# A change to a kernel

A Trainium2 kernel in raw Bass. Each change is traced through the code before it is run; then its result is given, and at the end why.

## The inputs

From the reference program:

~~~python
kernel_name = 'mk_flamingo_gated_d1_seqx_r8_34ac9a'
~~~

The reference program's inputs, by name, type and shape:

~~~text
x: float32 [16, 128, 256]
ctx_2048: float32 [16, 128, 256]
g_xattn: float32 [1]
g_ffn: float32 [1]
L0_xattn_ssm_kernel: float32 [16, 256]
L0_xattn_D: float32 [16]
L0_ffn_w_norm: float32 [256]
L0_ffn_w_router: float32 [256, 32]
L0_ffn_w_gate: float32 [32, 256, 176]
L0_ffn_w_up: float32 [32, 256, 176]
L0_ffn_w_down: float32 [32, 176, 256]
L0_ffn_sw_gate: float32 [256, 704]
L0_ffn_sw_up: float32 [256, 704]
L0_ffn_sw_down: float32 [704, 256]
L0_ffn_w_shared_gate: float32 [256, 1]
~~~

## The kernel

This version passes the check below. Parts that the changes do not touch are left out, as marked.

~~~python
from contextlib import ExitStack
import concourse.bass as bass
from concourse import mybir
F32 = mybir.dt.float32
F32R = mybir.dt.float32r
BF16 = mybir.dt.bfloat16
U32 = mybir.dt.uint32
ALU = mybir.AluOpType
ACT = mybir.ActivationFunctionType
AX = mybir.AxisListType
P = 128
B, S, L = 16, 128, 256
HD = 8
H = S // HD
G, GB = 4, 4
NP_ = H // 2
E, K, F = 32, 4, 176
FC = F // 2
CAP = 128
FS = 704
NF = FS // P
FR = FS - NF * P
NJ = NF + 1
UNITS = NJ + GB
ROW = L + E + 1
NR = E + 1
ACCR = B * S + CAP
KPAD = 384
KVR = 8
HPARTS = 4
NPRE, NW, NX, NO = 5, 16, 8, 8
CLOSE, TAIL = 24, 2
FAR = 1.0e6
LN_EPS, RMS_EPS = 1e-5, 1e-6
UNIT_AT = {(1, 6): 0, (1, 7): 1,
           (2, 0): 2, (2, 1): 3, (2, 2): 4, (2, 3): 5, (2, 4): 6, (2, 5): 7, (2, 6): 8, (2, 7): 9,
           (3, 0): 10, (3, 2): 11, (3, 3): 12, (3, 5): 13, (3, 6): 14, (3, 7): 15}
LATE = 16
UNITS_EXPERT = range(31, 40)
def flamingo_block(nc, x, ctx_in, g_xattn, g_ffn, ssm_kernel, ssm_D, w_norm, w_router, w_gate, w_up,
                   w_down, sw_gate, sw_up, sw_down, w_shared_gate, out):
    scratch_k = nc.dram_tensor("taps", [H, KPAD], F32).ap()
    buf = nc.dram_tensor("dispatched", [E * CAP, ROW], F32).ap()
    accs = [nc.dram_tensor(f"expert_sum{i}", [ACCR, L], F32).ap() for i in range(3)]
    with ExitStack() as stack:
        def sb(name, shape, dt=F32):
            return stack.enter_context(nc.sbuf_tensor(name, shape, dt))
        def ps(name, shape):
            return stack.enter_context(nc.psum_tensor(name, shape, F32))
        def sem(name):
            return stack.enter_context(nc.semaphore(name))
        def f32(ap):
            return ap.bitcast(F32)
        def parts(whole, sizes):
            at, got = 0, []
            for n in sizes:
                got.append(whole[:, at:at + n])
                at += n
            return got
        x_sb = sb("x_sb", [P, B, L])
        WGU, WD = 2 * 2 * F, 2 * L
        WSLOT = WGU + WD
        c_sizes = [H * L, 2 * NP_ * 16 * HD, 2 * NP_ * 16 * HD, KVR * 16 * 48, 2 * 16 * HD * HD, 2 * 2 * GB * S, GB * L, GB * L]
        e_sizes = [(NW - NPRE) * WSLOT, NX * ROW, NO * L, 2 * F, 2 * F, 2 * 2 * CAP, 2 * 2 * CAP]
        arena = sb("arena", [P, max(sum(c_sizes), sum(e_sizes))])
        c = parts(arena, c_sizes)
        TT = c[0].rearrange("m (h l) -> m h l", h=H)
        kT = c[1].rearrange("m (g p e i) -> m g p e i", g=2, p=NP_, i=HD)
        qT = c[2].rearrange("l (g p e i) -> l g p e i", g=2, p=NP_, i=HD)
        kv = c[3].rearrange("m (p e n) -> m p e n", p=KVR, n=48)
        Z = c[4].rearrange("l (a e j i) -> l a e j i", a=2, e=16, j=HD)
        oT = c[5].rearrange("l (g e s) -> l g e s", g=2, s=S)
        ctx_st = c[6].rearrange("p (b l) -> p b l", l=L)
        q_st = c[7].rearrange("p (b l) -> p b l", l=L)
        kp = c[4][0:H, 0:KPAD]
        k_raw = c[4][0:H, KPAD:KPAD + L]
        c = parts(arena, e_sizes)
        pre = sb("first_slots", [P, NPRE * WSLOT])
        slots = [pre[:, e * WSLOT:(e + 1) * WSLOT] for e in range(NPRE)]
        slots += [c[0][:, e * WSLOT:(e + 1) * WSLOT] for e in range(NW - NPRE)]
        wgu = [w[:, 0:WGU].rearrange("p (w c f) -> p w c f", w=2, c=2) for w in slots]
        wd = [w[0:FC, WGU:].rearrange("p (c f) -> p c f", c=2) for w in slots]
        xe = c[1].rearrange("p (e r) -> p e r", e=NX)
        ye = c[2].rearrange("p (e l) -> p e l", e=NO)
        sge = c[3].rearrange("p (e f) -> p e f", e=2)
        ae = c[4].rearrange("p (e f) -> p e f", e=2)
        aeT = c[5][0:FC].rearrange("p (e c n) -> p e c n", e=2, c=2)
        xeT = c[6].rearrange("p (e c n) -> p e c n", e=2, c=2)
        s_sizes = [NJ * GB * S, 2 * GB * S, 2 * 2 * GB * S, 2 * 2 * GB * S, 2 * 2 * FS, 2 * 2 * FS]
        with nc.sbuf_tensor("shared", [P, sum(s_sizes)], F32) as shared:
            pass
        LO, HI = 0, 1
        act = sb("act", [P, NJ, GB * S])
        silu_s = sb("silu", [P, 2, GB * S])
        xnT = [sb("xnT_" + n, [P, 2, 2, GB * S], F32R) for n in ("low", "high")]
        swgu = [sb("swgu_" + n, [P, 2, 2 * FS], F32R) for n in ("low", "high")]
        swgu_raw = parts(shared, s_sizes)[4].rearrange("p (c f) -> p c f", c=2)
        sums = [shared[:, i * B * L:(i + 1) * B * L].rearrange("p (i b l) -> p i b l", i=2 * G, b=2) for i in range(3)]
        xnT_f = sb("xnT", [P, 2, GB * S])
        swd = sb("swd", [P, NJ, L])
        wr = sb("wr", [P, 2, NR])
        rows = sb("rows", [P, 2, GB, ROW])
        wsg = sb("wsg", [P, 2])
        wn = sb("wn", [P, 2])
        ident = sb("ident", [P, P])
        tri = sb("tri", [P, P], BF16)
        ones = sb("ones", [P, P], BF16)
        iota_e = sb("iota_e", [P, E])
        slot0 = sb("slot0", [P, E])
        limit = sb("limit", [P, E])
        tok = sb("tok", [P, B])
        d_sb = sb("d_sb", [H, 1])
        gates = sb("gates", [P, 2])
        tg = sb("tg", [P, 2])
        neg_half = sb("neg_half", [P, 2 * GB])
        zrow = sb("zrow", [P, ROW])
        st6 = sb("st6", [P, GB, 6])
        mvq = sb("mvq", [P, GB, 2])
# ... lines 119 to 139 left out
        M = sb("M", [P, GB, E], BF16)
# ... lines 141 to 145 left out
        dsu = sb("dsu", [P, 2, GB * K], U32)
        ide = sb("ide", [P, NO], U32)
        Y = ps("Y", [P, 4, 512])
        pg = ps("pg", [P, 512])
        pu = ps("pu", [P, 512])
        pd = ps("pd", [P, 512])
        pm = ps("pm", [P, 512])
        first_banks = [pg, pu, pd, pm]
        def k_bank(g, b):
            return first_banks[b] if g == 0 else pd[:, 0:2 * P]
        def q_bank(g, b):
            return Y[:, b] if g == 0 else pd[:, 2 * P:4 * P]
        def late_bank(t, half):
            return pd if t == G - 1 and half else pm
        def down_out(b):
            return (pg, pu)[b % 2][:, 0:L]
        def gu_out(e):
            return Y[:, e % 2, 0:2 * F]
        def xt_out(e):
            return Y[:, 2, 0:2 * CAP]
        def at_out(e):
            return pm[0:FC, 0:2 * CAP]
        def y_out(e):
            return (pd[:], Y[:, 3])[e % 2][:, 0:L]
        names = """ker_in k_zero taps_ready taps_out gate_in wr_in wn_in wr_ready sw_in swd_in w_high w_low
            buf_init acc_init z_ready ident_ready consts out_done tanh_done
            stats_ready rq_ready nbq_ready q_ready k_tr q_tr k_evac q_evac kv_ready conv_done y_used o_ready
            oT_done x1_half x1_ready powed nb_ready coef_ready xn_ready base_ready xn_tr xnT_f xnT_high xnT_low
            lg_done topk_ready ix_done exp_done m_ready rank_done rank_used dst_ready rows_ready
            gate_done up_done silu_done act_ready down_done down_used dve pool
            e_tr e_xT e_gu e_silu e_act e_atr e_aT e_y e_yout fin_add""".split()
        s = {n: sem(n) for n in names}
        x_sem = [sem(f"x_in{g}") for g in range(G)]
        ctx_sem = [sem(f"ctx_in{i}") for i in range(GB)]
        disp_sem = [sem(f"dispatched{t}") for t in range(G)]
        hankel_sem = [sem(f"hankel_in{i}") for i in range(HPARTS)]
        gu_sem = [sem(f"gate_up_weights_in{i}") for i in range(NW)]
        wd_sem = [sem(f"down_weights_in{i}") for i in range(NW)]
        xe_sem = [sem(f"xe_in{i}") for i in range(NX)]
        add_sem = [sem(f"added{i}") for i in range(3)]
        fin_sem = [[sem(f"sum{a}_in{i}") for i in range(2 * G)] for a in range(3)]
        def sum_of(e):
            if e < CLOSE:
                return e % 3
            return e % 2 if e < E - TAIL else 0
        def adds_before(e):
            return 16 * sum(sum_of(i) == sum_of(e) for i in range(e))
        def all_added(a):
            return 16 * sum(sum_of(e) == a for e in range(E))
        def load_x(eng, g):
            eng.dma_start(x_sb[:, GB * g:GB * g + GB, :],
                          x[GB * g:GB * g + GB].rearrange("b s l -> s b l")).then_inc(x_sem[g], 16)
        def load_ctx(eng, t):
            eng.dma_start(ctx_st[:, t % GB, :], ctx_in[t]).then_inc(ctx_sem[t % GB], 16)
        block = stack.enter_context(nc.Block())
        @block.sync
        def _(sp):
            sp.dma_start(k_raw, ssm_kernel).then_inc(s["ker_in"], 16)
            sp.dma_start(d_sb[:], ssm_D.rearrange("(h o) -> h o", o=1)).then_inc(s["ker_in"], 16)
            load_x(sp, 1)
            sp.wait_ge(s["taps_ready"], 1)
# ... lines 207 to 213 left out
            def more_ctx(g):
                for t in range(GB * g, GB * g + GB):
                    sp.wait_ge(s["k_tr"], t - GB + 1)
                    load_ctx(sp, t)
# ... lines 218 to 224 left out
            for j, w in enumerate((sw_gate, sw_up)):
                w = w.rearrange("(p c) f -> p c f", c=2)
                rest = 2 * NF * P + j * FR
                sp.dma_start(swgu_raw[:, :, j * NF * P:(j + 1) * NF * P], w[:, :, 0:NF * P]).then_inc(s["sw_in"], 16)
                sp.dma_start(swgu_raw[:, :, rest:rest + FR], w[:, :, NF * P:]).then_inc(s["sw_in"], 16)
            load_x(sp, 3)
            sp.wait_ge(s["z_ready"], 1)
            sp.dma_start(buf.rearrange("(e p) r -> p e r", p=P),
                         zrow[:].rearrange("p (o r) -> p o r", o=1).broadcast_to([P, E, ROW])).then_inc(s["buf_init"], 16)
            more_ctx(2)
            sp.dma_start(swd[:, 0:NF, :], sw_down[0:NF * P, :].rearrange("(j p) l -> p j l", p=P)).then_inc(s["swd_in"], 16)
            sp.dma_start(swd[0:FR, NF, :], sw_down[NF * P:FS, :]).then_inc(s["swd_in"], 16)
            def weights(e):
                w = e % NW
                for j, src in enumerate((w_gate, w_up)):
                    sp.dma_start(wgu[w][:, j], src[e].rearrange("(p c) f -> p c f", c=2)).then_inc(gu_sem[w], 16)
                sp.dma_start(wd[w], w_down[e].rearrange("(p c) f -> p c f", c=2)).then_inc(wd_sem[w], 16)
            for a in accs:
                sp.dma_start(a.rearrange("(n p) l -> p n l", p=P),
                             zrow[:, 0:L].rearrange("p (o r) -> p o r", o=1).broadcast_to([P, ACCR // P, L])).then_inc(s["acc_init"], 16)
            for e in range(NPRE):
                weights(e)
            more_ctx(3)
            sp.wait_ge(s["conv_done"], NP_ * G)
            sp.wait_ge(s["o_ready"], NP_ * G)
            sp.wait_ge(s["oT_done"], 2 * G)
            for e in range(NPRE, NW):
                weights(e)
            def load_xe(e):
                sp.dma_start(xe[:, e % NX, :], buf[e * CAP:(e + 1) * CAP, :]).then_inc(xe_sem[e % NX], 16)
            for t in range(G):
                sp.wait_ge(disp_sem[t], 16 * GB * K)
            for e in range(NX):
                load_xe(e)
            PACE = [e + 3 * e // 4 for e in range(E - NW)]
            for e in range(E):
                for j in range(E - NW):
                    if PACE[j] == e:
                        sp.wait_ge(s["e_y"], e + 1)
                        weights(j + NW)
                if e + NX < E:
                    sp.wait_ge(s["e_yout"], e + 1)
                    load_xe(e + NX)
            def load_sum(a):
                sp.wait_ge(add_sem[a], all_added(a))
                for i in range(2 * G):
                    sp.dma_start(sums[a][:, i], accs[a][i * 2 * P:(i + 1) * 2 * P, :].rearrange("(b p) l -> p b l", p=P)
                                 ).then_inc(fin_sem[a][i], 16)
            sp.wait_ge(s["down_used"], GB * G)
            load_sum(2)
            load_sum(1)
            load_sum(0)
            for i in range(2 * G):
                sp.wait_ge(s["fin_add"], i + 1)
                sp.dma_start(out[2 * i:2 * i + 2].rearrange("b s l -> s b l"), x_sb[:, 2 * i:2 * i + 2, :]).then_inc(s["out_done"], 16)
            sp.wait_ge(s["out_done"], 16 * 2 * G)
        @block.gpsimd
        def _(pool):
            n = [0]
            def link(ins):
                n[0] += 1
                ins.then_inc(s["pool"], 1)
                pool.wait_ge(s["pool"], n[0])
            pool.memset(kp[:, L:KPAD], 0.0).then_inc(s["k_zero"], 1)
            link(pool.memset(ident[:], 0.0))
            pool.affine_select(out=ident[:], in_=ident[:], compare_op=ALU.not_equal, fill=1.0, base=0,
                               pattern=[[-1, P]], channel_multiplier=1).then_inc(s["ident_ready"], 1)
            link(pool.memset(neg_half[:], -0.5))
            last_slot = pool.to_reg(E * CAP - 1)
            last_row = pool.to_reg(ACCR - 1)
            link(pool.memset(zrow[:], 0.0))
            link(pool.iota(ide[:, 0:1], pattern=[[0, 1]], base=B * S, channel_multiplier=1))
            pool.tensor_copy(zrow[:, ROW - 1:ROW], ide[:, 0:1]).then_inc(s["z_ready"], 1)
            def query_pow(g):
                pool.wait_ge(s["stats_ready"], g + 1)
                pool.tensor_tensor(rq[:], vq[:], neg_half[:, 0:GB], ALU.pow).then_inc(s["rq_ready"], 1)
            def products(g, p):
                pool.wait_ge(s["k_evac"], GB * (g + 1))
                if g:
                    pool.wait_ge(s["conv_done"], NP_ * (g - 1) + p + 1)
                k = kT[:, g % 2, p]
                o = kv[:, p % KVR].rearrange("m e (a r t) -> m e a r t", a=3, r=4)
                for blk, (lo, hi) in enumerate(((0, 0), (0, 4), (4, 4))):
                    i0 = k[:, :, lo:lo + 4].rearrange("m e (r t) -> m e r t", t=1).broadcast_to([P, 16, 4, 4])
                    i1 = k[:, :, hi:hi + 4].rearrange("m e (t r) -> m e t r", t=1).broadcast_to([P, 16, 4, 4])
                    ins = pool.tensor_tensor(o[:, :, blk], i0, i1, ALU.mult)
                ins.then_inc(s["kv_ready"], 1)
            def send(t, i):
                if i == 0:
                    pool.wait_ge(s["buf_init"], 16)
                    pool.wait_ge(s["dst_ready"], t + 1)
                    pool.wait_ge(s["rows_ready"], t + 1)
                    pool.wait_ge(s["xn_ready"], t + 1)
                for j in range(2 * i, 2 * i + 2):
                    pool.indirect_dma_start(buf, bass.IndirectOffsetOnAxis(ap=dsu[:, t % 2, j:j + 1], axis=0),
                                            rows[:, t % 2, j // K, :], None, bounds_check=last_slot, oob_is_err=False
                                            ).then_inc(disp_sem[t], 16)
            def token_pow(t):
                pool.wait_ge(s["x1_ready"], t + 1)
                pool.tensor_tensor(rs[:].rearrange("p a b -> p (a b)"), vs[:].rearrange("p a b -> p (a b)"), neg_half[:],
                                   ALU.pow).then_inc(s["powed"], 1)
            def xn_low(t, c):
                pool.wait_ge(s["xnT_high"], 2 * t + c + 1)
                pool.tensor_tensor(xnT[LO][:, t % 2, c], xnT_f[:, c], f32(xnT[HI][:, t % 2, c]), ALU.subtract
                                   ).then_inc(s["xnT_low"], 1)
# ... lines 330 to 345 left out
            for c in range(2):
                pool.wait_ge(s["w_high"], c + 1)
                pool.tensor_tensor(swgu[LO][:, c], swgu_raw[:, c], f32(swgu[HI][:, c]), ALU.subtract).then_inc(s["w_low"], 1)
            query_pow(2)
            for p in range(4):
                products(1, p)
            for g in range(1, G):
                t = g - 1
                for p in range(NP_):
                    if g >= 2 and p < 7:
                        send(t - 1, p + 1)
                    if p < 4:
# ... lines 358 to 360 left out
                    if p == 1:
                        token_pow(t)
                    if p == 3 and g + 2 < G:
                        query_pow(g + 2)
                    if p in (4, 5):
                        xn_low(t, p - 4)
                    if p == 7:
                        send(t, 0)
            for i in range(1, 5):
                send(G - 2, i)
            token_pow(G - 1)
            for i in range(5, 8):
                send(G - 2, i)
            for c in range(2):
                xn_low(G - 1, c)
            for i in range(8):
                send(G - 1, i)
            pool.wait_ge(s["acc_init"], 48)
            for e in range(E):
                a = sum_of(e)
                pool.wait_ge(s["e_yout"], e + 1)
                if adds_before(e):
                    pool.wait_ge(add_sem[a], adds_before(e))
                pool.indirect_dma_start(accs[a], bass.IndirectOffsetOnAxis(ap=ide[:, e % NO:e % NO + 1], axis=0),
                                        ye[:, e % NO, :], None, compute_op=ALU.add, bounds_check=last_row
                                        ).then_inc(add_sem[a], 16)
        @block.scalar
        def _(act_e):
            load_x(act_e, 0)
            for b in range(GB):
                load_ctx(act_e, b)
            def k_evac(g, b):
                act_e.wait_ge(s["k_tr"] if g == 0 else s["q_tr"], GB * g + b + 1)
                if g >= 2:
                    act_e.wait_ge(s["kv_ready"], NP_ * (g - 1))
                act_e.activation(kT[:, g % 2].rearrange("m p (c b h) i -> m c p b (h i)", c=2, b=GB)[:, :, :, b],
                                 k_bank(g, b)[:, 0:2 * P].rearrange("m (c p r) -> m c p r", c=2, p=NP_), ACT.Copy
                                 ).then_inc(s["k_evac"], 1)
            def q_evac(g, b):
                act_e.wait_ge(s["q_tr"], GB * g + b + 1)
                if g >= 2:
                    act_e.wait_ge(s["y_used"], NP_ * (g - 1))
                act_e.activation(qT[:, g % 2].rearrange("m p (h c b) i -> m c (p h) b i", c=2, b=GB)[:, :, :, b],
                                 q_bank(g, b)[:, 0:2 * P].rearrange("m (c h i) -> m c h i", c=2, i=HD), ACT.Copy
                                 ).then_inc(s["q_evac"], 1)
            def query(g, b):
                act_e.wait_ge(s["nbq_ready"], g)
                act_e.wait_ge(s["q_tr"], GB * (g - 1) + b + 1)
                act_e.activation(q_st[:, b].rearrange("p (c l) -> p c l", c=2)[:, :, ::-1],
                                 x_sb[:, GB * g + b].rearrange("p (c l) -> p c l", c=2), ACT.Identity,
                                 bias=nbq[:, g % 2, b:b + 1], scale=rqs[:, g % 2, b:b + 1]).then_inc(s["q_ready"], 1)
            def silu(n):
                gs, j = n // UNITS, n % UNITS
                if j >= NJ:
                    return
                k = NJ * gs + j
                act_e.wait_ge(s["gate_done"], k + 1)
                if k >= 2:
                    act_e.wait_ge(s["act_ready"], k - 1)
                if j < NF:
                    ins = act_e.activation(silu_s[:, k % 2], pg[:], ACT.Silu)
                else:
                    ins = act_e.activation(silu_s[P - FR:P, k % 2], pg[0:FR, :], ACT.Silu)
                ins.then_inc(s["silu_done"], 1)
            def token_rows(t):
                act_e.wait_ge(s["nb_ready"], t + 1)
                if t >= 2:
                    act_e.wait_ge(disp_sem[t - 2], 16 * GB * K)
                for b in range(GB):
                    ins = act_e.activation(rows[:, t % 2, b, 0:L], x_sb[:, GB * t + b], ACT.Identity,
                                           bias=nb1[:, b:b + 1], scale=rs[:, 1, b:b + 1])
                ins.then_inc(s["xn_ready"], 1)
            def xn_evac(t, c):
                act_e.wait_ge(s["xn_tr"], 2 * t + c + 1)
                if t:
                    act_e.wait_ge(s["lg_done"], t)
                    act_e.wait_ge(s["xnT_low"], 2 * t)
                act_e.activation(xnT_f[:, c], late_bank(t, c)[:], ACT.Copy, scale=wn[:, c:c + 1]).then_inc(s["xnT_f"], 1)
            def xn_high(t, c):
                act_e.wait_ge(s["xnT_f"], 2 * t + c + 1)
                if t >= 2:
                    act_e.wait_ge(s["gate_done"], NJ * (t - 1))
                act_e.activation(xnT[HI][:, t % 2, c], xnT_f[:, c], ACT.Copy).then_inc(s["xnT_high"], 1)
            def exps(t):
                act_e.wait_ge(s["topk_ready"], t + 1)
                for b in range(GB):
                    act_e.activation(ex[:, b, :], lg[:, b, 0:E], ACT.Exp, bias=nmx[:, b:b + 1], accum_out=esum[:, b:b + 1])
                act_e.activation(ez[:], lg[:, :, E], ACT.Exp, scale=-1.0).then_inc(s["exp_done"], 1)
            def base_rows(t):
                act_e.wait_ge(s["coef_ready"], t + 1)
                act_e.wait_ge(s["xn_ready"], t + 1)
                for b in range(GB):
                    xb = x_sb[:, GB * t + b]
                    ins = act_e.activation(xb, xb, ACT.Identity, bias=bb[:, b:b + 1], scale=ba[:, b:b + 1])
                ins.then_inc(s["base_ready"], 1)
# ... lines 456 to 461 left out
            act_e.wait_ge(s["wr_in"], 32)
            act_e.activation(wr[:, :, E], wsg[:], ACT.Copy).then_inc(s["wr_ready"], 1)
            act_e.wait_ge(s["wn_in"], 16)
            for b in range(GB):
# ... lines 466 to 470 left out
            for c in range(2):
                act_e.activation(swgu[HI][:, c], swgu_raw[:, c], ACT.Copy).then_inc(s["w_high"], 1)
            query(2, 0)
            for g in range(1, G):
# ... lines 475 to 506 left out
            for n in range(LATE + 5, UNITS_EXPERT[0]):
                silu(n)
            def e_xT(e):
                act_e.wait_ge(s["e_tr"], e + 1)
                if e >= 2:
                    act_e.wait_ge(s["e_gu"], e - 1)
                for c in range(2):
                    ins = act_e.activation(xeT[:, e % 2, c, :], xt_out(e)[:, c * P:(c + 1) * P], ACT.Copy, scale=wn[:, c:c + 1])
                ins.then_inc(s["e_xT"], 1)
            def e_silu(e):
                act_e.wait_ge(s["e_gu"], e + 1)
                if e >= 2:
                    act_e.wait_ge(s["e_act"], e - 1)
                act_e.activation(sge[:, e % 2, :], gu_out(e)[:, 0:F], ACT.Silu).then_inc(s["e_silu"], 1)
            e_xT(0)
            e_xT(1)
            for e in range(E):
                e_silu(e)
                if e + 2 < E:
                    e_xT(e + 2)
                if 1 <= e <= len(UNITS_EXPERT):
                    silu(UNITS_EXPERT[e - 1])
        @block.vector
        def _(dve):
            n = [0]
            def mark(ins):
                n[0] += 1
                ins.then_inc(s["dve"], 1)
                return n[0]
            def after(k):
                dve.wait_ge(s["dve"], k)
            def link(ins):
                after(mark(ins))
            def x_tile(g, b):
                return x_sb[:, GB * g + b]
            dve.wait_ge(s["ker_in"], 32)
            link(dve.tensor_copy(kp[:, 0:L], k_raw[:, ::-1]))
            dve.wait_ge(s["k_zero"], 1)
            dve.tensor_tensor(kp[:, L - 1:L], kp[:, L - 1:L], d_sb[:], ALU.add).then_inc(s["taps_ready"], 1)
            def q_stats(g):
                dve.wait_ge(x_sem[g], 16)
                for b in range(GB):
                    ins = dve.bn_stats(st6[:, b, :], x_tile(g, b))
                link(ins)
                for b in range(GB):
                    ins = dve.bn_aggr(mvq[:, b, :], st6[:, b, :])
                link(ins)
                if g:
                    dve.wait_ge(s["rq_ready"], g)
                dve.tensor_scalar(vq[:], mvq[:, :, 1], LN_EPS, None, ALU.add).then_inc(s["stats_ready"], 1)
            def q_coef(g):
                dve.wait_ge(s["rq_ready"], g + 1)
                if g >= 3:
                    dve.wait_ge(s["q_ready"], GB * (g - 1))
                dve.tensor_copy(rqs[:, g % 2], rq[:])
                dve.scalar_tensor_tensor(out=nbq[:, g % 2], in0=mvq[:, :, 0], scalar=-1.0, in1=rq[:], op0=ALU.mult, op1=ALU.mult
                                         ).then_inc(s["nbq_ready"], 1)
            q_stats(0)
            dve.wait_ge(s["rq_ready"], 1)
            for b in range(GB):
                dve.tensor_scalar(q_st[:, b].rearrange("p (c l) -> p c l", c=2)[:, :, ::-1],
                                  x_tile(0, b).rearrange("p (c l) -> p c l", c=2), mvq[:, b, 0:1], rq[:, b:b + 1],
                                  ALU.subtract, ALU.mult).then_inc(s["q_ready"], 1)
            q_stats(1)
            def mult(g, p):
# ... lines 572 to 587 left out
            def reduce(g, p):
                k = NP_ * g + p
                dve.wait_ge(s["y_used"], k + 1)
                if g >= 2:
                    dve.wait_ge(s["oT_done"], 2 * (g - 1))
                dve.tensor_reduce(oT[:, g % 2, :, 2 * HD * p:2 * HD * (p + 1)].rearrange("l e (a j) -> l a e j", a=2),
                                  Z[:, p % 2].rearrange("l (a e) j t -> l a e j t", a=2), AX.X, ALU.add).then_inc(s["o_ready"], 1)
            def use(n):
                gs, j = n // UNITS, n % UNITS
                k = NJ * gs + j
                if j < NJ:
                    dve.wait_ge(s["silu_done"], k + 1)
                    if j < NF:
                        dve.wait_ge(s["up_done"], NF * gs + j + 1)
                        ins = dve.tensor_tensor(act[:, j, :], silu_s[:, k % 2], pu[:], ALU.mult)
                    else:
                        ins = dve.tensor_tensor(act[0:FR, j, :], silu_s[P - FR:P, k % 2], pg[P - FR:P, :], ALU.mult)
                    ins.then_inc(s["act_ready"], 1)
                else:
                    b = j - NJ
                    dve.wait_ge(s["down_done"], GB * gs + b + 1)
                    dve.wait_ge(s["base_ready"], gs + 1)
                    dve.scalar_tensor_tensor(out=x_tile(gs, b), in0=down_out(b), scalar=sgf[:, gs, b:b + 1], in1=x_tile(gs, b),
                                             op0=ALU.mult, op1=ALU.add).then_inc(s["down_used"], 1)
            x1_mark, sgf_mark = {}, {}
            def x1(t, half):
                dve.wait_ge(s["oT_done"], 2 * t + half + 1)
                if t == 0 and half == 0:
                    dve.wait_ge(s["tanh_done"], 1)
                o = late_bank(t, half)[:].rearrange("p (b c l) -> p b c l", b=2, c=2)
                for i in range(2):
                    xt = x_tile(t, 2 * half + i).rearrange("p (c l) -> p c l", c=2)
                    ins = dve.scalar_tensor_tensor(out=xt, in0=o[:, i, :, ::-1], scalar=tg[:, 0:1], in1=xt,
                                                   op0=ALU.mult, op1=ALU.add)
                ins.then_inc(s["x1_half"], 1)
            def token_stats(t):
                dve.wait_ge(s["x1_half"], 2 * t + 2)
                for b in range(GB):
                    ins = dve.bn_stats(sx6[:, b, :], x_tile(t, b))
                x1_mark[t] = mark(ins)
            def token_vars(t):
# ... lines 629 to 636 left out
                dve.tensor_scalar(vs[:, 1], mv[:, :, 1], 1.0 + RMS_EPS, RMS_EPS * LN_EPS, ALU.mult, ALU.add)
                dve.tensor_scalar(vs[:, 0], mv[:, :, 1], LN_EPS, None, ALU.add).then_inc(s["x1_ready"], 1)
            def token_shift(t):
                dve.wait_ge(s["powed"], t + 1)
                if t:
                    dve.wait_ge(s["xn_ready"], t)
                dve.scalar_tensor_tensor(out=nb1[:], in0=mv[:, :, 0], scalar=-1.0, in1=rs[:, 1], op0=ALU.mult, op1=ALU.mult
                                         ).then_inc(s["nb_ready"], 1)
            def token_coef(t):
                if t:
                    dve.wait_ge(s["base_ready"], t)
                link(dve.tensor_scalar(ba[:], rs[:, 0], tg[:, 1:2], None, ALU.mult))
                link(dve.scalar_tensor_tensor(out=bb[:], in0=mv[:, :, 0], scalar=-1.0, in1=ba[:], op0=ALU.mult, op1=ALU.mult))
                dve.tensor_scalar(ba[:], ba[:], 1.0, None, ALU.add).then_inc(s["coef_ready"], 1)
            def top(t):
                dve.wait_ge(s["lg_done"], t + 1)
                if t:
                    dve.wait_ge(s["exp_done"], t)
                link(dve.tensor_copy(lg[:], pm[:, 0:GB * NR].rearrange("p (b n) -> p b n", b=GB)))
                for b in range(GB):
                    ins = dve.max(mx[:, b, :], lg[:, b, 0:E])
                link(ins)
                dve.tensor_scalar(nmx[:], mx[:, :, 0], -1.0, None, ALU.mult).then_inc(s["topk_ready"], 1)
            def top_index(t):
                for b in range(GB):
                    ins = dve.max_index(ix[:, b, :], mx[:, b, :], lg[:, b, 0:E])
                ins.then_inc(s["ix_done"], 1)
                dve.wait_ge(s["ix_done"], t + 1)
                link(dve.tensor_copy(ixf[:], ix[:]))
                link(dve.tensor_tensor(oh[:], iota_e[:].rearrange("p (a b e) -> p a b e", a=1, b=1).broadcast_to([P, GB, K, E]),
                                       ixf[:, :, 0:K].rearrange("p b (k e) -> p b k e", e=1).broadcast_to([P, GB, K, E]),
                                       ALU.is_equal))
            def top_masks(t):
                if t:
                    dve.wait_ge(s["rank_done"], t)
                with nc.allow_low_precision(reason="sums of zeros and at most one 1"):
                    dve.tensor_reduce(M[:], oh[:].rearrange("p b k e -> p b e k"), AX.X, ALU.add).then_inc(s["m_ready"], 1)
            def token_gates(t):
                dve.wait_ge(s["exp_done"], t + 1)
# ... lines 676 to 690 left out
            def token_slots(t):
# ... lines 692 to 694 left out
                link(dve.tensor_tensor(ge[:], rk[:], limit[:].rearrange("p (b e) -> p b e", b=1).broadcast_to([P, GB, E]), ALU.is_ge))
                dve.tensor_tensor(carry[:], carry[:], pm[:, GB * E:(GB + 1) * E], ALU.add).then_inc(s["rank_used"], 1)
                link(dve.scalar_tensor_tensor(out=rk[:], in0=ge[:], scalar=FAR, in1=rk[:], op0=ALU.mult, op1=ALU.add))
                link(dve.tensor_tensor(pk[:], oh[:], rk[:].rearrange("p b (k e) -> p b k e", k=1).broadcast_to([P, GB, K, E]), ALU.mult))
# ... lines 699 to 759 left out
            for k in range(LATE + 4, UNITS_EXPERT[0]):
                use(k)
            def e_act(e):
                dve.wait_ge(s["e_silu"], e + 1)
                if e >= 2:
                    dve.wait_ge(s["e_atr"], e - 1)
                dve.tensor_tensor(ae[:, e % 2, :], sge[:, e % 2, :], gu_out(e)[:, F:2 * F], ALU.mult).then_inc(s["e_act"], 1)
            def e_aT(e):
                dve.wait_ge(s["e_atr"], e + 1)
                if e >= 2:
                    dve.wait_ge(s["e_y"], e - 1)
                dve.tensor_copy(aeT[:, e % 2], at_out(e).rearrange("f (c n) -> f c n", c=2)).then_inc(s["e_aT"], 1)
            def e_yout(e):
                if e >= NO:
                    dve.wait_ge(add_sem[sum_of(e - NO)], adds_before(e - NO) + 16)
                dve.wait_ge(s["e_y"], e + 1)
                dve.tensor_copy(ide[:, e % NO:e % NO + 1], xe[:, e % NX, ROW - 1:ROW])
                dve.tensor_scalar(ye[:, e % NO, :], y_out(e), xe[:, e % NX, L + e:L + e + 1], None, ALU.mult
                                  ).then_inc(s["e_yout"], 1)
            e_act(0)
            e_act(1)
            e_aT(0)
            for e in range(E):
                if e + 2 < E:
                    e_act(e + 2)
                if e + 1 < E:
                    e_aT(e + 1)
                e_yout(e)
                if e < len(UNITS_EXPERT):
                    use(UNITS_EXPERT[e])
            def add_sum(a, i):
                dve.wait_ge(fin_sem[a][i], 16)
                xs = x_sb[:, 2 * i:2 * i + 2, :]
                return dve.tensor_tensor(xs, xs, sums[a][:, i], ALU.add)
            for a in (2, 1):
                for i in range(2 * G):
                    ins = add_sum(a, i)
                link(ins)
            for i in range(2 * G):
                add_sum(0, i).then_inc(s["fin_add"], 1)
        @block.tensor
        def _(pe):
            def k_tr(g, b):
                pe.wait_ge(ctx_sem[b], 16 * (g + 1))
                if g:
                    pe.wait_ge(s["q_evac"], GB * g + b)
                for c in range(2):
                    ins = pe.transpose(k_bank(g, b)[:, c * P:(c + 1) * P], ctx_st[:, b, c * P:(c + 1) * P], ident[:])
                ins.then_inc(s["k_tr"], 1)
            def q_tr(g, b):
                pe.wait_ge(s["q_ready"], GB * g + b + 1)
                for c in range(2):
                    ins = pe.transpose(q_bank(g, b)[:, c * P:(c + 1) * P], q_st[:, b, c * P:(c + 1) * P], ident[:])
                ins.then_inc(s["q_tr"], 1)
            def conv(g, p):
                k = NP_ * g + p
                pe.wait_ge(s["kv_ready"], k + 1)
                if k >= 2:
                    pe.wait_ge(s["y_used"], k - 1)
                else:
                    pe.wait_ge(s["q_evac"], 2 * k + 2)
                for hh in range(2):
                    h = 2 * p + hh
                    if g == 0 and h % (H // HPARTS) == 0:
                        pe.wait_ge(hankel_sem[h // (H // HPARTS)], 16)
                    yv = Y[:, 2 * (p % 2) + hh, :].rearrange("l (c b n) -> l c b n", c=2, b=GB)[:, :, :, 0:48]
                    kvv = kv[:, p % KVR].rearrange("m (c b h) n -> m c b h n", c=2, b=GB)[:, :, :, hh]
                    pe.matmul(yv[:, 0], TT[:, h, P:L], kvv[:, 0], start=True, stop=True)
                    pe.matmul(yv[:, 1], TT[:, h, 0:P], kvv[:, 0], start=True, stop=False)
                    ins = pe.matmul(yv[:, 1], TT[:, h, P:L], kvv[:, 1], start=False, stop=True)
                ins.then_inc(s["conv_done"], 1)
            PARTS = ((HI, HI), (HI, LO), (LO, HI))
            def split_product(out_, gs, col):
                n = len(PARTS) * 2
                for k in range(n):
                    c = k // len(PARTS)
                    a, b = PARTS[k % len(PARTS)]
                    ins = pe.matmul(out_, swgu[a][:, c, col:col + P], xnT[b][:, gs % 2, c, :], start=(k == 0), stop=(k == n - 1))
                return ins
            def gate(gs, j):
                k = NJ * gs + j
                if j == 0:
                    pe.wait_ge(s["w_low"], 2)
                    pe.wait_ge(s["xnT_low"], 2 * gs + 2)
                    if gs:
                        pe.wait_ge(s["down_used"], GB * gs)
                if k:
                    pe.wait_ge(s["silu_done"], k)
                split_product(pg[:], gs, j * P if j < NF else 2 * NF * P).then_inc(s["gate_done"], 1)
            def up(gs, j):
                k = NJ * gs + j
                if j < NF:
                    if k:
                        pe.wait_ge(s["act_ready"], k)
                    split_product(pu[:], gs, (NF + j) * P).then_inc(s["up_done"], 1)
            def down(gs, b):
                if b == 0:
                    pe.wait_ge(s["swd_in"], 32)
                    pe.wait_ge(s["act_ready"], NJ * gs + NJ)
                if b >= 2:
                    pe.wait_ge(s["down_used"], GB * gs + b - 1)
                for j in range(NJ):
                    w = min(P, FS - j * P)
                    ins = pe.matmul(down_out(b), act[0:w, j, b * S:(b + 1) * S], swd[0:w, j, :], start=(j == 0), stop=(j == NJ - 1))
                ins.then_inc(s["down_done"], 1)
            def unit(n):
                gs, j = n // UNITS, n % UNITS
                if j < NJ:
                    gate(gs, j)
                    up(gs, j)
                else:
                    down(gs, j - NJ)
# ... lines 872 to 882 left out
            def xn_transposes(t, c):
                pe.wait_ge(s["xn_ready"], t + 1)
                if c and late_bank(t, c) is pm:
                    pe.wait_ge(s["xnT_f"], 2 * t + 1)
                for b in range(GB):
                    ins = pe.transpose(late_bank(t, c)[:, b * S:(b + 1) * S], rows[:, t % 2, b, c:L:2], ident[:])
                ins.then_inc(s["xn_tr"], 1)
            def logits(t):
                pe.wait_ge(s["wr_ready"], 1)
                pe.wait_ge(s["xnT_f"], 2 * t + 2)
                for b in range(GB):
                    for c in range(2):
                        ins = pe.matmul(pm[:, b * NR:(b + 1) * NR], xnT_f[:, c, b * S:(b + 1) * S], wr[:, c, :],
                                        start=(c == 0), stop=(c == 1))
                ins.then_inc(s["lg_done"], 1)
# ... lines 898 to 958 left out
            def x_tr(e):
                pe.wait_ge(xe_sem[e % NX], 16 * (e // NX) + 16)
                if e == 0:
                    pe.wait_ge(s["y_used"], NP_ * G)
                if e:
                    pe.wait_ge(s["e_xT"], e)
                for c in range(2):
                    ins = pe.transpose(xt_out(e)[:, c * P:(c + 1) * P], xe[:, e % NX, c:L:2], ident[:])
                ins.then_inc(s["e_tr"], 1)
            def gate_up_e(e):
                pe.wait_ge(gu_sem[e % NW], 32 * (e // NW) + 32)
                pe.wait_ge(s["e_xT"], e + 1)
                if e >= 2:
                    pe.wait_ge(s["e_act"], e - 1)
                for c in range(2):
                    ins = pe.matmul(gu_out(e), xeT[:, e % 2, c, :], wgu[e % NW][:, :, c, :], start=(c == 0), stop=(c == 1))
                ins.then_inc(s["e_gu"], 1)
            def a_tr(e):
                pe.wait_ge(s["e_act"], e + 1)
                if e == 0:
                    pe.wait_ge(s["rank_used"], G)
                else:
                    pe.wait_ge(s["e_aT"], e)
                for c in range(2):
                    ins = pe.transpose(at_out(e)[:, c * CAP:(c + 1) * CAP], ae[:, e % 2, c:F:2], ident[:])
                ins.then_inc(s["e_atr"], 1)
            def down_e(e):
                pe.wait_ge(wd_sem[e % NW], 16 * (e // NW) + 16)
                pe.wait_ge(s["e_aT"], e + 1)
                if e >= 2:
                    pe.wait_ge(s["e_yout"], e - 1)
                for c in range(2):
                    ins = pe.matmul(y_out(e), aeT[:, e % 2, c, :], wd[e % NW][:, c, :], start=(c == 0), stop=(c == 1))
                ins.then_inc(s["e_y"], 1)
            x_tr(0)
            x_tr(1)
            gate_up_e(0)
            x_tr(2)
            gate_up_e(1)
            a_tr(0)
            for e in range(E):
                if e + 3 < E:
                    x_tr(e + 3)
                if e + 2 < E:
                    gate_up_e(e + 2)
                if e + 1 < E:
                    a_tr(e + 1)
                down_e(e)
                if e < len(UNITS_EXPERT):
                    unit(UNITS_EXPERT[e])
_INS = ['x', 'ctx_2048', 'g_xattn', 'g_ffn', 'L0_xattn_ssm_kernel', 'L0_xattn_D', 'L0_ffn_w_norm', 'L0_ffn_w_router',
        'L0_ffn_w_gate', 'L0_ffn_w_up', 'L0_ffn_w_down', 'L0_ffn_sw_gate', 'L0_ffn_sw_up', 'L0_ffn_sw_down',
        'L0_ffn_w_shared_gate']
def kernel(**inputs):
    import numpy as _np
    import concourse.bacc as _bacc
    from concourse import mybir as _mybir
    from concourse.bass_utils import run_bass_kernel_spmd as _run
    nc = _bacc.Bacc("TRN2", target_bir_lowering=False, num_devices=1)
    arrays, args = {}, []
    for name in _INS:
        a = _np.ascontiguousarray(inputs[name])
        arrays[f"in_{name}_dram"] = a
        args.append(nc.dram_tensor(f"in_{name}_dram", a.shape, _mybir.dt.from_np(a.dtype), kind="ExternalInput").ap())
    args.append(nc.dram_tensor("out_0_dram", (B, S, L), F32, kind="ExternalOutput").ap())
    flamingo_block(nc, *args)
    r = _run(nc, [arrays], core_ids=[0])
    return r.results[0]["out_0_dram"]
~~~

## The check

Each version is built for the chip and then run in the instruction-level simulator with its race detector on. The run must end, and the outputs must be finite and agree with the reference within bounds. A version can fail by a data race, a semaphore race, a deadlock, NaN or inf, wrong values, a read of memory that it has not written, or a refusal by the build. The simulator fills memory that was never written with NaN and refuses most reads of bytes that still belong to an earlier tile.

## Change 1, to the kernel above

~~~diff
--- before.py
+++ after.py
@@ -29,7 +29,10 @@
 KVR = 8
 HPARTS = 4
 NPRE, NW, NX, NO = 5, 16, 8, 8
-CLOSE, TAIL = 24, 2
+CLOSE, OWN = 24, 4
+ADDED = E - OWN
+OHN = 512
+ONEHOT_AT = 23
 FAR = 1.0e6
 LN_EPS, RMS_EPS = 1e-5, 1e-6
 UNIT_AT = {(1, 6): 0, (1, 7): 1,
@@ -61,8 +64,12 @@
         WGU, WD = 2 * 2 * F, 2 * L
         WSLOT = WGU + WD
         c_sizes = [H * L, 2 * NP_ * 16 * HD, 2 * NP_ * 16 * HD, KVR * 16 * 48, 2 * 16 * HD * HD, 2 * 2 * GB * S, GB * L, GB * L]
-        e_sizes = [(NW - NPRE) * WSLOT, NX * ROW, NO * L, 2 * F, 2 * F, 2 * 2 * CAP, 2 * 2 * CAP]
-        arena = sb("arena", [P, max(sum(c_sizes), sum(e_sizes))])
+        e_sizes = [(NW - NPRE) * WSLOT, NX * ROW, NO * L, 2 * F, 2 * F, 2 * 2 * CAP, 2 * 2 * CAP, OHN]
+        n_arena = max(sum(c_sizes), sum(e_sizes))
+        with nc.sbuf_tensor("arena", [P, n_arena], F32) as arena:
+            pass
+        onehot = sb("onehot", [P, OWN, B * S], F32R)
+        sb("arena_rest", [P, n_arena - OWN * B * S])
         c = parts(arena, c_sizes)
         TT = c[0].rearrange("m (h l) -> m h l", h=H)
         kT = c[1].rearrange("m (g p e i) -> m g p e i", g=2, p=NP_, i=HD)
@@ -86,17 +93,20 @@
         ae = c[4].rearrange("p (e f) -> p e f", e=2)
         aeT = c[5][0:FC].rearrange("p (e c n) -> p e c n", e=2, c=2)
         xeT = c[6].rearrange("p (e c n) -> p e c n", e=2, c=2)
-        s_sizes = [NJ * GB * S, 2 * GB * S, 2 * 2 * GB * S, 2 * 2 * GB * S, 2 * 2 * FS, 2 * 2 * FS]
+        iota_t = c[7]
+        NY = OWN * L
+        s_sizes = [2 * 2 * FS, 2 * 2 * FS, NJ * GB * S, 2 * GB * S, 2 * 2 * GB * S, 2 * 2 * GB * S, 2 * GB * S]
         with nc.sbuf_tensor("shared", [P, sum(s_sizes)], F32) as shared:
             pass
         LO, HI = 0, 1
+        swgu = [sb("swgu_" + n, [P, 2, 2 * FS], F32R) for n in ("low", "high")]
         act = sb("act", [P, NJ, GB * S])
         silu_s = sb("silu", [P, 2, GB * S])
         xnT = [sb("xnT_" + n, [P, 2, 2, GB * S], F32R) for n in ("low", "high")]
-        swgu = [sb("swgu_" + n, [P, 2, 2 * FS], F32R) for n in ("low", "high")]
-        swgu_raw = parts(shared, s_sizes)[4].rearrange("p (c f) -> p c f", c=2)
-        sums = [shared[:, i * B * L:(i + 1) * B * L].rearrange("p (i b l) -> p i b l", i=2 * G, b=2) for i in range(3)]
         xnT_f = sb("xnT", [P, 2, GB * S])
+        swgu_raw = parts(shared, s_sizes)[0].rearrange("p (c f) -> p c f", c=2)
+        y_split = [swgu[LO].rearrange("p c f -> p (c f)")[:, i * NY:(i + 1) * NY].rearrange("p (e l) -> p e l", l=L) for i in range(2)]
+        sums = [shared[:, 2 * NY + i * B * L:2 * NY + (i + 1) * B * L].rearrange("p (b l) -> p b l", l=L) for i in range(3)]
         swd = sb("swd", [P, NJ, L])
         wr = sb("wr", [P, 2, NR])
         rows = sb("rows", [P, 2, GB, ROW])
@@ -159,6 +169,8 @@
             return pd if t == G - 1 and half else pm
         def down_out(b):
             return (pg, pu)[b % 2][:, 0:L]
+        def own_out(i):
+            return (pg, pu, Y[:, 2], Y[:, 0], Y[:, 1], pm, pd, Y[:, 3])[i][:, 0:2 * L]
         def gu_out(e):
             return Y[:, e % 2, 0:2 * F]
         def xt_out(e):
@@ -173,7 +185,7 @@
             oT_done x1_half x1_ready powed nb_ready coef_ready xn_ready base_ready xn_tr xnT_f xnT_high xnT_low
             lg_done topk_ready ix_done exp_done m_ready rank_done rank_used dst_ready rows_ready
             gate_done up_done silu_done act_ready down_done down_used dve pool
-            e_tr e_xT e_gu e_silu e_act e_atr e_aT e_y e_yout fin_add""".split()
+            e_tr e_xT e_gu e_silu e_act e_atr e_aT e_y e_yout iota_ready onehot_done y_high y_low own_done fin_add""".split()
         s = {n: sem(n) for n in names}
         x_sem = [sem(f"x_in{g}") for g in range(G)]
         ctx_sem = [sem(f"ctx_in{i}") for i in range(GB)]
@@ -182,16 +194,18 @@
         gu_sem = [sem(f"gate_up_weights_in{i}") for i in range(NW)]
         wd_sem = [sem(f"down_weights_in{i}") for i in range(NW)]
         xe_sem = [sem(f"xe_in{i}") for i in range(NX)]
+        sum2_added = sem("sum2_added")
         add_sem = [sem(f"added{i}") for i in range(3)]
-        fin_sem = [[sem(f"sum{a}_in{i}") for i in range(2 * G)] for a in range(3)]
+        FINE = (2, 2, 1)
+        fin_sem = [[sem(f"sum{a}_in{i}") for i in range(FINE[a] * G)] for a in range(3)]
         def sum_of(e):
             if e < CLOSE:
                 return e % 3
-            return e % 2 if e < E - TAIL else 0
+            return e % 2
         def adds_before(e):
             return 16 * sum(sum_of(i) == sum_of(e) for i in range(e))
         def all_added(a):
-            return 16 * sum(sum_of(e) == a for e in range(E))
+            return 16 * sum(sum_of(e) == a for e in range(ADDED))
         def load_x(eng, g):
             eng.dma_start(x_sb[:, GB * g:GB * g + GB, :],
                           x[GB * g:GB * g + GB].rearrange("b s l -> s b l")).then_inc(x_sem[g], 16)
@@ -267,16 +281,15 @@
                     load_xe(e + NX)
             def load_sum(a):
                 sp.wait_ge(add_sem[a], all_added(a))
-                for i in range(2 * G):
-                    sp.dma_start(sums[a][:, i], accs[a][i * 2 * P:(i + 1) * 2 * P, :].rearrange("(b p) l -> p b l", p=P)
+                n = FINE[a] * G
+                rows_ = B * S // n
+                for i in range(n):
+                    sp.dma_start(sums[a][:, i * B // n:(i + 1) * B // n], accs[a][i * rows_:(i + 1) * rows_, :].rearrange("(b p) l -> p b l", p=P)
                                  ).then_inc(fin_sem[a][i], 16)
             sp.wait_ge(s["down_used"], GB * G)
             load_sum(2)
+            load_sum(0)
             load_sum(1)
-            load_sum(0)
-            for i in range(2 * G):
-                sp.wait_ge(s["fin_add"], i + 1)
-                sp.dma_start(out[2 * i:2 * i + 2].rearrange("b s l -> s b l"), x_sb[:, 2 * i:2 * i + 2, :]).then_inc(s["out_done"], 16)
             sp.wait_ge(s["out_done"], 16 * 2 * G)
         @block.gpsimd
         def _(pool):
@@ -375,8 +388,10 @@
                 xn_low(G - 1, c)
             for i in range(8):
                 send(G - 1, i)
+            pool.iota(iota_t, pattern=[[1, OHN]], base=0, channel_multiplier=0, allow_small_or_imprecise_dtypes=True
+                      ).then_inc(s["iota_ready"], 1)
             pool.wait_ge(s["acc_init"], 48)
-            for e in range(E):
+            for e in range(ADDED):
                 a = sum_of(e)
                 pool.wait_ge(s["e_yout"], e + 1)
                 if adds_before(e):
@@ -384,6 +399,10 @@
                 pool.indirect_dma_start(accs[a], bass.IndirectOffsetOnAxis(ap=ide[:, e % NO:e % NO + 1], axis=0),
                                         ye[:, e % NO, :], None, compute_op=ALU.add, bounds_check=last_row
                                         ).then_inc(add_sem[a], 16)
+            for i in range(2 * G):
+                pool.wait_ge(fin_sem[2][i // 2], 16)
+                xs = x_sb[:, 2 * i:2 * i + 2, :]
+                pool.tensor_tensor(xs, xs, sums[2][:, 2 * i:2 * i + 2], ALU.add).then_inc(sum2_added, 1)
         @block.scalar
         def _(act_e):
             load_x(act_e, 0)
@@ -518,6 +537,9 @@
                 if e >= 2:
                     act_e.wait_ge(s["e_act"], e - 1)
                 act_e.activation(sge[:, e % 2, :], gu_out(e)[:, 0:F], ACT.Silu).then_inc(s["e_silu"], 1)
+            def y_high(e):
+                act_e.wait_ge(s["e_yout"], e + 1)
+                act_e.activation(y_split[HI][:, e - ADDED], ye[:, e % NO, :], ACT.Copy).then_inc(s["y_high"], 1)
             e_xT(0)
             e_xT(1)
             for e in range(E):
@@ -526,6 +548,12 @@
                     e_xT(e + 2)
                 if 1 <= e <= len(UNITS_EXPERT):
                     silu(UNITS_EXPERT[e - 1])
+                if e > ADDED:
+                    y_high(e - 1)
+            y_high(E - 1)
+            for i in range(2 * G):
+                act_e.wait_ge(s["fin_add"], i + 1)
+                act_e.dma_start(out[2 * i:2 * i + 2].rearrange("b s l -> s b l"), x_sb[:, 2 * i:2 * i + 2, :]).then_inc(s["out_done"], 16)
         @block.vector
         def _(dve):
             n = [0]
@@ -773,9 +801,23 @@
                 if e >= NO:
                     dve.wait_ge(add_sem[sum_of(e - NO)], adds_before(e - NO) + 16)
                 dve.wait_ge(s["e_y"], e + 1)
-                dve.tensor_copy(ide[:, e % NO:e % NO + 1], xe[:, e % NX, ROW - 1:ROW])
+                if e < ADDED:
+                    dve.tensor_copy(ide[:, e % NO:e % NO + 1], xe[:, e % NX, ROW - 1:ROW])
                 dve.tensor_scalar(ye[:, e % NO, :], y_out(e), xe[:, e % NX, L + e:L + e + 1], None, ALU.mult
                                   ).then_inc(s["e_yout"], 1)
+            def onehot_part(i, k):
+                if i == 0 and k == 0:
+                    dve.wait_ge(s["iota_ready"], 1)
+                if k == 0:
+                    dve.wait_ge(s["e_y"], ONEHOT_AT + 2 * i)
+                ins = dve.tensor_scalar(onehot[:, i, k * OHN:(k + 1) * OHN], iota_t, xe[:, (ADDED + i) % NX, ROW - 1:ROW], -1.0 * k * OHN,
+                                        ALU.subtract, ALU.is_equal)
+                if k == 3:
+                    ins.then_inc(s["onehot_done"], 1)
+            def y_low(e):
+                dve.wait_ge(s["y_high"], e - ADDED + 1)
+                dve.tensor_tensor(y_split[LO][:, e - ADDED], ye[:, e % NO, :], f32(y_split[HI][:, e - ADDED]), ALU.subtract
+                                  ).then_inc(s["y_low"], 1)
             e_act(0)
             e_act(1)
             e_aT(0)
@@ -787,16 +829,31 @@
                 e_yout(e)
                 if e < len(UNITS_EXPERT):
                     use(UNITS_EXPERT[e])
+                for k in range(4 * OWN):
+                    if ONEHOT_AT + k // 2 == e:
+                        onehot_part(k // 4, k % 4)
+                if e > ADDED:
+                    y_low(e - 1)
+            y_low(E - 1)
             def add_sum(a, i):
                 dve.wait_ge(fin_sem[a][i], 16)
                 xs = x_sb[:, 2 * i:2 * i + 2, :]
-                return dve.tensor_tensor(xs, xs, sums[a][:, i], ALU.add)
-            for a in (2, 1):
-                for i in range(2 * G):
-                    ins = add_sum(a, i)
-                link(ins)
+                return dve.tensor_tensor(xs, xs, sums[a][:, 2 * i:2 * i + 2], ALU.add)
+            def add_own(i):
+                dve.wait_ge(s["own_done"], i + 1)
+                after(sum1_mark[i])
+                xs = x_sb[:, 2 * i:2 * i + 2, :]
+                dve.tensor_tensor(xs, xs, own_out(i).rearrange("p (b l) -> p b l", b=2), ALU.add).then_inc(s["fin_add"], 1)
+            sum1_mark = {}
             for i in range(2 * G):
-                add_sum(0, i).then_inc(s["fin_add"], 1)
+                dve.wait_ge(sum2_added, i + 1)
+                k = mark(add_sum(0, i))
+            after(k)
+            for i in range(2 * G):
+                sum1_mark[i] = mark(add_sum(1, i))
+                if i:
+                    add_own(i - 1)
+            add_own(2 * G - 1)
         @block.tensor
         def _(pe):
             def k_tr(g, b):
@@ -1006,6 +1063,19 @@
                 down_e(e)
                 if e < len(UNITS_EXPERT):
                     unit(UNITS_EXPERT[e])
+            pe.wait_ge(s["down_used"], GB * G)
+            pe.wait_ge(s["onehot_done"], OWN)
+            for i in range(2 * G):
+                for b in range(2):
+                    for e in range(OWN):
+                        if i == 0 and b == 0:
+                            pe.wait_ge(s["y_low"], e + 1)
+                        if i == 2 and b == 0 and e == 0:
+                            pe.wait_ge(s["e_aT"], E)
+                        for part in (HI, LO):
+                            ins = pe.matmul(own_out(i)[:, b * L:(b + 1) * L], onehot[:, e, (2 * i + b) * S:(2 * i + b + 1) * S],
+                                            y_split[part][:, e], start=(e == 0 and part == HI), stop=(e == OWN - 1 and part == LO))
+                ins.then_inc(s["own_done"], 1)
 _INS = ['x', 'ctx_2048', 'g_xattn', 'g_ffn', 'L0_xattn_ssm_kernel', 'L0_xattn_D', 'L0_ffn_w_norm', 'L0_ffn_w_router',
         'L0_ffn_w_gate', 'L0_ffn_w_up', 'L0_ffn_w_down', 'L0_ffn_sw_gate', 'L0_ffn_sw_up', 'L0_ffn_sw_down',
         'L0_ffn_w_shared_gate']
~~~

### Trace

1. Hunks, in order.
- Constants: `TAIL` goes; `OWN=4`, `ADDED=28`, `OHN=512`, `ONEHOT_AT=23` come.
- Arena: becomes a freed allocation, with `onehot` [P,4,2048] F32R and `arena_rest` over the same bytes. `e_sizes` gains `iota_t` (512 words).
- `shared`: reordered. `swgu` moves to the front and `xnT_f` is counted inside. `y_split` lies over `swgu[LO]`; `sums` starts at word 2048.
- `own_out`: one of 8 banks per output pair.
- Semaphores: `iota_ready onehot_done y_high y_low own_done sum2_added`; `fin_sem` has 8, 8 and 4 entries.
- `sum_of`, `all_added`: 28 scattered experts.
- SP: `load_sum` in pieces, order 2, 0, 1; output stores move to ACT.
- Pool: iota, 28 adds, then adds of sum 2 into `x_sb`.
- ACT: `y_high` and the output stores.
- DVE: `ide` copy only for e<28; `onehot_part`, `y_low`, new final sums.
- PE: the one-hot matmuls into `own_out`.

2. Sizes. WSLOT = 704+512 = 1216. `e_sizes` = 13376+2312+2048+352+352+512+512+512 = 19976. `c_sizes` = 4096+2048+2048+6144+2048+2048+1024+1024 = 20480, still the maximum, so the arena does not grow; `onehot` (8192) plus the rest (12288) covers it exactly. `shared` = 2816+2816+3072+1024+2048+2048+1024 = 14848 words; the tensors behind it are `swgu`, `act`, `silu`, `xnT` and `xnT_f`, in that order and of those sizes. The last sum ends at 2048+3·4096 = 14336, inside.

3. Does `onehot` overwrite weights in use? Words 0..8191 are local slots 0..6, thus slots 5..11, which hold experts 21..27 in the second round. Row i=0 covers words 0..2047: slots 5 and 6, experts 21 and 22. `dve.wait_ge(s["e_y"], ONEHOT_AT + 2 * i)` gives 23, so `down_e(22)` is finished, and its gate/up matmul came earlier on PE. Row 1 covers slots 6..8 (up to expert 24) and waits for 25. Row 2 covers slots 8..10 (expert 26) and waits for 27. Row 3 covers slots 10 and 11 (expert 27) and waits for 29. No later `weights` call refills them, as the last expert in each slot is the one waited for. The write side is covered.

4. The read side of the same instruction: `xe[:, (ADDED + i) % NX, ROW - 1:ROW]`, i.e. slots 4, 5, 6, 7 holding experts 28..31. The writer is the DMA `load_xe(e)`, which increments `xe_sem[e % NX]`. For expert 28, SP issues it at e=20 after `sp.wait_ge(s["e_yout"], e + 1)`, value 21. The only wait on `xe_sem` is in `x_tr`: `pe.wait_ge(xe_sem[e % NX], 16 * (e // NX) + 16)`, 64 for expert 28. Question: has DVE learned, through PE, that this load landed?

5. The loop at e=23. `ONEHOT_AT + k // 2 == e` selects k=0,1, so `onehot_part(0,0)` and `(0,1)`. Before them DVE ran `e_act(25)` (e_silu ≥ 26), `e_aT(24)` (e_atr ≥ 25) and `e_yout(23)` (e_y ≥ 24). On PE, iteration 23 is `x_tr(26)`, `gate_up_e(25)`, `a_tr(24)`, `down_e(23)`. Thus e_y = 24 covers `x_tr` only up to 26. On ACT, `e_silu(25)` follows `e_xT(26)`, which needs e_tr ≥ 27: again expert 26. `x_tr(28)` comes at PE iteration 25. The `add_sem` wait in `e_yout(23)` concerns expert 15, and `iota_ready` comes from Pool ahead of its adds. None carries `xe_sem[4]` at 64.

6. Could an earlier completion on SP's queue stand in? Experts 26 and 28 use different DMAs and semaphores. The Trainium skill's DMA page says completion is not FIFO per issuing engine, and that dependent accesses need the completion semaphore. SP's issue of load 28 depends on `e_yout` ≥ 21, which DVE itself gave, but this orders the load after DVE's earlier reads, not before the new one. The read and the DMA write of slot 4 are therefore unordered.

7. The other rows. At e=24, k=2,3 (still row 0): PE iteration 24 reaches `x_tr(27)`, so expert 28 is still uncovered. At e=25, row 1 reads expert 29; e_y ≥ 26 covers `x_tr(28)` only: uncovered. At e=26, `x_tr(29)` is covered. At e=27, row 2 reads expert 30, and e_y ≥ 28 follows `x_tr(30)`: ordered. At e=29, row 3 reads expert 31, and `x_tr(31)` ran in iteration 28: ordered. So rows 0 and 1 lack an order, whatever the timings.

8. Operand legality and arithmetic of `onehot_part`: a [P,1] pointer scalar and an immediate; iota − row equals −512k where row = iota+512k, so column k·512+iota is marked. Empty slots carry rows ≥ 2048 and match nothing. Fine once the row word has arrived.

9. `iota_t` lies over old `q_st`, whose last reader is `q_tr` of g=3. Pool issues the iota after `xn_low(3, 1)`, whose `xnT_high` wait depends on the fourth group's transposes on PE, far after `q_tr`. DVE waits on `iota_ready`.

10. `y_split`: 2·1024 words inside the 2816 of `swgu[LO]`. ACT writes from e_yout ≥ 29, while the last gate units ran by expert 8. `y_low` waits on `y_high`, which follows `e_yout`, so its `ye` read is ordered. PE waits `y_low` ≥ e+1 on the first pair for all four, which implies `y_high`.

11. PSUM banks: `pg`/`pu` guarded by `down_used` 16; `Y[:,2]`, `Y[:,0]`, `Y[:,1]`, `pm` by e_aT = 32, which follows `e_act(31)`, `e_silu(31)` and `e_xT(31)`; `pd` and `Y[:,3]` by `y_low` = 4, following `e_yout(31)`. Each half of a bank closes its group before the other opens with `start`, so clearing the bits does no harm.

12. Final sums: Pool adds sum 2 after `fin_sem[2][i // 2]`; DVE adds sum 0 after `sum2_added`, `after(k)`, then sum 1, and `add_own` waits `sum1_mark[i]`. ACT stores after `fin_add`. SP waits for all 128 of `out_done`. Add counts over 28 experts agree between `all_added` and Pool's loop. No deadlock appears.

13. Weighing: all else traced closes. The unsynchronised read of `xe` slots 4 and 5 against `load_xe(28)` and `load_xe(29)` exists on every schedule as a missing order; a stale row number is only a possible consequence. The forecast is that the race detector reports the DVE read in `onehot_part` against the DMA write of `xe`.

Verdict before the run: it fails with a data race (chance of passing: 7 in 100).

### Result

The version failed with a data race.

~~~text
RaceCondition: Single-core race (core 0)
READ(arena) without proper synchronization with prior op WRITE(arena) that updates xe_in4 to 64, but this READ only waited on xe_in4 >= 48. The prior op is SDMA packets on HWDGE queue of SP (qSPDynamicHW) engines 0,1,2,3,4,5,6,7,8,9,10,11,12,13,14,15 (#149 on engine 0).
Prior Instruction I-256 :  SP DMACopy wait:S[e_yout]>=21 out=[dt.float32@arena_set+14532:[[20480, 128], [1, 289]]] in=[dt.float32@dispatched_set+1035776:[[289, 128], [1, 289]]] queue=qSPDynamicHW mode=Copy oob_is_err=True cce_op=AluOpType.bypass single_packet=False ant_dge_precooked=True  update:S[xe_in4]+=16
Current Instruction I-2242 : DVE TensorScalarPtr wait:S[e_y]>=23 out=[dt.float32r@onehot_set:[[8192, 128], [1, 512]]] in=[dt.float32@arena_set+19464:[[20480, 128], [1, 512]], dt.float32@arena_set+14820:[[20480, 128], [1, 1]], -0] op0=AluOpType.subtract reverse0=False op1=AluOpType.is_equal reverse1=False apply_transpose=False is_tensor_scalar_addr=False is_scalar_tensor_tensor=False is_tensor_tensor_scan=False negate_second_output=False 
~~~

## Trying a fix

Steps 4 to 7 found this fault. The DVE read at arena word 14820 is `ROW - 1` of slot 4 in `onehot_part(0, 0)`; I-256 is `load_xe(28)`, raising `xe_in4` to 64. DVE's order reaches only 48. Row 1 has the same gap on slot 5.

~~~diff
--- before.py
+++ after.py
@@ -811,4 +811,5 @@
                 if k == 0:
                     dve.wait_ge(s["e_y"], ONEHOT_AT + 2 * i)
+                    dve.wait_ge(xe_sem[(ADDED + i) % NX], 16 * ((ADDED + i) // NX) + 16)
                 ins = dve.tensor_scalar(onehot[:, i, k * OHN:(k + 1) * OHN], iota_t, xe[:, (ADDED + i) % NX, ROW - 1:ROW], -1.0 * k * OHN,
                                         ALU.subtract, ALU.is_equal)
~~~

Each one-hot row now waits for 64 on its own slot's semaphore, the last increment that slot receives, and its other three parts follow on DVE. Loads 28 to 31 need `e_yout` of 21 to 24, given before `onehot_part(0, 0)`, and no weight pacing beyond `e_y` 23, so no cycle should arise. The remaining risk is a second fault in the final sums or the one-hot matmuls that the race hid; steps 9 to 12 hold on recount, so passing is likely. Chance of passing: 91 in 100.

The patched version deadlocked.

~~~text
DeadlockException: Deadlock detected!
simulate(): machine quiescent with 6 timeline(s) still parked — deadlock:
  Core 0: ACT waits for DVE, DVE waits for ACT.
  Core 0: ACT is stuck at I-1239 (Activation, kernel.py:542): e_yout (Sem168) is 28 and must be >= 29. DVE I-2305 (TensorScalarPtr, kernel.py:806) would add 1, but comes 5 instructions after I-2298, where DVE is stuck; 3 more instructions would add to it.
  Core 0: DVE is stuck at I-2298 (EventSemaphore, just before kernel.py:794): e_silu (Sem163) is 30 and must be >= 31. ACT I-1242 (Activation, kernel.py:539) would add 1, but comes 2 instructions after I-1239, where ACT is stuck; 1 more instruction would add to it.
[cut]
~~~

### A second try, on top of the first

The run shows the race gone; a deadlock that it hid now shows, and the message is cut after two engines. ACT at I-1239 is `y_high(28)` in iteration 29, wanting `e_yout` 29 with 28 there. DVE gives it in iteration 28, but first meets `e_act(30)`, stuck at I-2298 wanting `e_silu` 31 with 30 there. That comes from ACT's `e_silu(30)`, in iteration 30, behind `y_high(28)`. The change's `y_high(e - 1)` sets this circle, and iteration 30 would repeat it with `y_high(29)` and `e_silu(31)`. The copy of expert e must follow `e_silu(e + 2)`, so the ACT lag becomes two, with experts 30 and 31 after the loop. DVE's `y_low(e - 1)` may stay, since `e_act(e + 1)` already stands before it.

~~~diff
--- before.py
+++ after.py
@@ -549,6 +549,7 @@
                 if 1 <= e <= len(UNITS_EXPERT):
                     silu(UNITS_EXPERT[e - 1])
-                if e > ADDED:
-                    y_high(e - 1)
+                if e > ADDED + 1:
+                    y_high(e - 2)
+            y_high(E - 2)
             y_high(E - 1)
             for i in range(2 * G):
~~~

ACT reaches `y_high(28)` after `e_silu(30)` and `y_high(29)` after `e_silu(31)`, so DVE can pass `e_act(30)` and `e_act(31)`. `y_low(28)` waits on ACT iteration 30, whose needs DVE met before it; `y_low(29)` likewise on iteration 31. Four copies remain, in order 28 to 31, so PE's counts hold. The end of the kernel has not yet run; a fault in the sums, the bank reuse or the values could still show there. Chance of passing: 88 in 100.

The patched version passed the check.

The patched version passed; it was not run on a chip. Both patches cure their faults, yet the new wait orders nothing new for rows 2 and 3, whose loads step 7 already found ordered. Row 1's wait was never tested alone. In ACT's order only the copies `y_high(28)` and `y_high(29)` come later, behind `e_silu(30)` and `e_silu(31)`; `y_high(30)` and `y_high(31)` keep their places. The first forecast's "steps 9 to 12 hold on recount" is false: step 12 denied the deadlock that followed.

## Why change 1 failed

The rule for the race comes from the simulator's message and the Trainium skill's DMA page: a load's data has landed only at the full count, and the order of issue does not stand in for it. Before the change, DVE's only read of a slot's row word was in `e_yout(e)`, behind `e_y` ≥ e+1, which follows `x_tr(e)` and its wait on `xe_sem`. A run on a chip could give wrong values, since a stale row number marks the wrong column.

The rule for the deadlock comes from the second run: each engine runs its waits in program order, so a wait must not need work that stands behind it in its own engine's program. Before the change, ACT had no wait on `e_yout` in the expert loop, so DVE could run `e_act(e + 2)` ahead of `e_yout(e)`.

The trace in hindsight. Steps 4 and 5 decided the race: the reads go to slots 4 to 7, and `e_y` of 24 reaches `x_tr(26)` only.

Step 12 is false where it says "No deadlock appears", as the second run shows, and step 13's "all else traced closes" falls with it. The patched version does not have this cycle. The first message settles row 0; row 1's race on expert 29 (step 7) follows from the code but was not reported by a run.

To carry over. When a change adds a reader of a DMA-loaded slot, find which wait carries that load's full count to the reading engine. When it adds a wait inside a software-pipelined loop, check that the awaited engine does not first need work that stands behind the wait in the waiting engine's program, such as a later iteration.
